# A change to a kernel

A Trainium2 kernel in raw Bass. Each change is traced through the code before it is run; then its result is given, and at the end why.

## The inputs

From the reference program:

~~~python
kernel_name = 'mk_cond_seq_d4_seqx_r4_241ec6'
~~~

The reference program's inputs, by name, type and shape:

~~~text
x: float32 [2, 1024, 288]
cond_1152: float32 [2, 288]
L0_cond_P: float32 [288, 64]
L0_cond_W: float32 [2016, 288]
L0_cond_b: float32 [2016]
L1_cond_w_adaln: float32 [288, 1728]
L1_cond_b_adaln: float32 [1728]
L1_cond_w_qkv: float32 [288, 864]
L1_cond_b_qkv: float32 [864]
L1_cond_w_proj: float32 [288, 288]
L1_cond_b_proj: float32 [288]
L1_cond_w_gate: float32 [288, 4]
L1_cond_w1: float32 [4, 288, 1152]
L1_cond_b1: float32 [4, 1152]
L1_cond_w2: float32 [4, 1152, 288]
L1_cond_b2: float32 [4, 288]
L2_cond_w_qkv: float32 [288, 864]
L2_cond_b_qkv: float32 [864]
L2_cond_w_proj: float32 [288, 288]
L2_cond_b_proj: float32 [288]
L2_cond_qn_g: float32 [18]
L2_cond_qn_b: float32 [18]
L2_cond_kn_g: float32 [18]
L2_cond_kn_b: float32 [18]
L2_cond_w1: float32 [288, 1152]
L2_cond_b1: float32 [1152]
L2_cond_w2: float32 [1152, 288]
L2_cond_b2: float32 [288]
L2_cond_w_ada: float32 [288, 1728]
L2_cond_b_ada: float32 [1728]
L3_cond_W_qkv: float32 [288, 864]
L3_cond_b_qkv: float32 [864]
L3_cond_W_proj: float32 [288, 288]
L3_cond_b_proj: float32 [288]
L3_cond_W_fc1: float32 [288, 1152]
L3_cond_b_fc1: float32 [1152]
L3_cond_W_fc2: float32 [1152, 288]
L3_cond_b_fc2: float32 [288]
L3_cond_W_ada: float32 [288, 1728]
L3_cond_b_ada: float32 [1728]
~~~

## The kernel

This version passes the check below. Parts that the changes do not touch are left out, as marked.

~~~python
from contextlib import ExitStack, contextmanager
from itertools import count
import concourse.bass as bass
from concourse import mybir
F32 = mybir.dt.float32
F32R = mybir.dt.float32r
ACT = mybir.ActivationFunctionType
ALU = mybir.AluOpType
AX = mybir.AxisListType.X
P = 128
NB, SEQ, C = 2, 1024, 288
TOK = NB * SEQ
TILES = TOK // P
TPB = SEQ // P
NH, HD = 16, 18
HP = 32
QUADS = NH // 4
NQ = NB * QUADS
CH = 512
CPB = SEQ // CH
TPC = CH // P
# ... lines 22 to 25 left out
KT = FF // P
NE = 4
RD = 64
SCALE = float(HD) ** -0.5
# ... lines 30 to 32 left out
SUMCOL = HD
@contextmanager
def signals(nc, tag):
    made = []
    def make(name):
        made.append(nc.alloc_semaphore(tag + name))
        return made[-1]
    yield make
    nc.clear_and_free_semaphores(made)
    nc.all_engine_barrier()
# ... lines 43 to 65 stand in the diff
            pool.wait_ge(made, 2)
            pool.affine_select(out=b, in_=b, compare_op=ALU.is_ge, fill=0.0,
                               base=HD - 1, pattern=[[HP, 4], [0, HP]], channel_multiplier=-1).then_inc(made, 1)
            pool.wait_ge(made, 3)
            pool.affine_select(out=b, in_=b, compare_op=ALU.is_ge, fill=0.0,
                               base=HD - 1, pattern=[[0, 4], [-1, HP]], channel_multiplier=0).then_inc(made, 1)
            pool.wait_ge(made, 4)
    center = ctx.enter_context(nc.sbuf_tensor("center", [P, P], F32))
    with nc.Block() as block:
# ... lines 75 to 81 stand in the diff
    gate_scr = nc.dram_tensor("gate_scr", (3, 2, P, NB, C), F32, kind="Internal").ap()
    rot = ctx.enter_context(nc.sbuf_tensor("rot", [RD, NB, RD], F32))
    k.update(fm=fm, gate_scr=gate_scr, rot=rot)
    with ExitStack() as ph:
        sb = lambda n, s, dt=F32: ph.enter_context(nc.sbuf_tensor("c_" + n, s, dt))
        sem = ph.enter_context(signals(nc, "c_"))
        condT = sb("condT", [96, 3, NB])
        sig = sb("sig", [96, 3, NB])
        rep = sb("rep", [96, 3, NB, P])
        wfm = sb("wfm", [96, 2, 3, 4 * CP])
# ... lines 92 to 101 left out
        small, silu_done, sig_done, rep_done = sem("small"), sem("silu"), sem("sig"), sem("rep")
        ada = [sem(f"ada{p}") for p in range(2)]
        rw = [sem(f"rw{p}") for p in range(2)]
        mm_f, mm_g, mm_v, got_f, got_g, got_v, sent = (
            sem("mm_f"), sem("mm_g"), sem("mm_v"), sem("got_f"), sem("got_g"), sem("got_v"), sem("sent"))
        block = ph.enter_context(nc.Block())
        @block.sync
        def _(sp):
# ... lines 110 to 122 left out
            for b in range(NB):
                sp.dma_start(rot[:, b, :], vrow[b:b + 1, :].rearrange("o (i j) -> o i j", i=RD)).then_inc(sent, 16)
            for l in range(3):
                sp.wait_ge(got_g, 4 * (l + 1))
                for g in range(2):
                    sp.dma_start(gate_scr[l, g], gates[l][:, g, :, :]).then_inc(sent, 16)
            sp.wait_ge(sent, 32 + 96)
# ... lines 130 to 141 left out
        def _(dve):
            dve.wait_ge(small, 16 * 9)
            dve.wait_ge(sig_done, 1)
            dve.tensor_tensor(silu[:, :, :], condT[:, :, :], sig[:, :, :], ALU.mult).then_inc(silu_done, 1)
            dve.wait_ge(silu_done, 1)
            dve.tensor_copy(rep[:, :, :, :], silu[:, :, :].unsqueeze(3).broadcast_to([96, 3, NB, P])).then_inc(rep_done, 1)
# ... lines 148 to 151 left out
            for l in range(3):
                dve.wait_ge(mm_f, l + 1)
                dve.tensor_tensor(fm[l][:, :, :, :], psf[:, l % 2, 0:FT * 4 * NB].rearrange("p (f m b) -> p f m b", f=FT, m=4),
                                  bfm[:, l, :, :].unsqueeze(3).broadcast_to([P, FT, 4, NB]), ALU.add).then_inc(got_f, 1)
# ... lines 156 to 194 left out
def rotate(nc, d, k, x):
    ident, rot = k["ident"], k["rot"]
    W = C
    with ExitStack() as ph:
        sb = lambda n, s, dt=F32: ph.enter_context(nc.sbuf_tensor("r_" + n, s, dt))
        sem = ph.enter_context(signals(nc, "r_"))
# ... lines 201 to 205 left out
        sc = sb("sc", [P, 16])
        xT = sb("xT", [96, 3, TOK])
        skew = sb("skew", [RD, 4, RD])
        ex = sb("ex", [RD, 2, 4, RD])
# ... lines 210 to 223 left out
        loaded, xloaded, dv, row, row2, sel_ok, nsq_ok, nrm_ok, upd, mm, dd, xo = (
            sem("loaded"), sem("xloaded"), sem("dve_self"), sem("row"), sem("row2"), sem("sel"), sem("nsq"), sem("nrm"),
# ... lines 226 to 234 left out
        def _(pool):
# ... lines 236 to 242 left out
            pool.affine_select(out=N1[:, 0, :], in_=A[0:RD, 0:RD], compare_op=ALU.is_gt, fill=0.0,
                               base=0, pattern=[[-1, RD]], channel_multiplier=1).then_inc(xo, 1)
# ... lines 245 to 424 left out
        sb = lambda n, s, dt=F32: ph.enter_context(nc.sbuf_tensor(tag + n, s, dt))
# ... lines 426 to 482 left out
    def transpose(self, pe, i, c):
        pe.wait_ge(self.s_xn, i * CPB + c + 1)
        pe.wait_ge(self.s_y, i * CPB + c + 1)
        for f in range(FT):
            for t in range(TPC):
                r = pe.transpose(self.psT[:, f, t * P:(t + 1) * P], self.xn[:, c, t, f * P:(f + 1) * P], self.k["ident"][:, :])
        r.then_inc(self.s_T, 1)
def project_qkv(nc, d, k, l, x, qk_scr, v_scr):
    norm = l == 1
    RING = 2 if norm else 4
    NQK = 2 * QUADS
    NM, NV = CPB * NQK, CPB * TPC
    MM0 = NM + NV
    with ExitStack() as ph:
        tag = f"q{l}_"
        sb = lambda n, s, dt=F32: ph.enter_context(nc.sbuf_tensor(tag + n, s, dt))
        sem = ph.enter_context(signals(nc, tag))
# ... lines 500 to 530 left out
        sent = [sem(f"sent{n}") for n in range(4)]
        vsent = [sem(f"vsent{n}") for n in range(2)]
        block = ph.enter_context(nc.Block())
        use = lambda i, c, w: i * (NM + NV) + c * (NQK + TPC) + w
# ... lines 535 to 582 left out
        def _(act):
# ... lines 584 to 588 left out
            act.activation(W8[:, :], raw[:, 2, :], ACT.Copy).then_inc(w_h, 1)
            act.wait_ge(small, 48 if norm else 32)
            with act.Fori(0, NB) as i:
                prep.deviation(act, i)
                for c in range(CPB):
                    act.wait_ge(mm, use(i, c + 1, 0))
                    prep.high(act, i, c, XH[:, c, :, :], X8[:, c, :])
                for c in range(CPB):
                    for n in range(NQK if not norm else NQK + 3):
                        if not norm:
                            act.wait_ge(mm, use(i, c, TPC + n) + 1 + MM0)
# ... lines 600 to 608 left out
                        if 2 <= n <= NQK + 1:
# ... lines 610 to 612 left out
                            act.activation(sdev[:, :], psV[:, :], ACT.Sqrt, bias=k["eps"][:, 1:2]).then_inc(p_dev, 1)
                        if n >= 3:
# ... lines 615 to 618 left out
                            act.activation(hst[:, m % 4, :], qn[:, m % 2, :], ACT.Identity,
                                           bias=gb[:, w + 1:w + 2], scale=gb[:, w:w + 1]).then_inc(out_h, 1)
        @block.vector
        def _(dve):
            dve.sem_inc(prep.s_y, 1)
            dve.sem_inc(freed, RING)
            if norm:
                dve.sem_inc(out_l, 2)
                dve.sem_inc(p_rdev, 1)
                dve.sem_inc(p_qn, 2)
            dve.wait_ge(small, 48 if norm else 32)
            with dve.Fori(0, NB) as i:
# ... lines 631 to 633 left out
                for c in range(CPB):
                    for t in range(TPC):
                        dve.wait_ge(mm, use(i, c, t) + 1 + MM0)
                        dve.wait_ge(vsent[t % 2], (i * (NV // 2) + (c * TPC + t) // 2 + 1) * 16)
                        dve.tensor_tensor(vst[:, t % 2, :], ps[:, t % RING, :], bv[:, :], ALU.add).then_inc(freed, 1)
                    for n in range(NQK if not norm else NQK + 3):
                        if not norm:
                            dve.wait_ge(out_h, tile(i, c, n) + 3)
                            dve.wait_ge(mm, use(i, c, TPC + n) + 1 + MM0)
                            slot_free(dve, i, c, n)
                            dve.scalar_tensor_tensor(out=lst[:, n % 4, :], in0=ps[:, (TPC + n) % RING, :],
                                                     scalar=bqk[:, n:n + 1], in1=hst[:, n % 4, :].bitcast(F32),
                                                     op0=ALU.add, op1=ALU.subtract).then_inc(freed, 1)
                            continue
                        if n < NQK:
                            dve.wait_ge(mm, use(i, c, TPC + n) + 1 + MM0)
                            dve.wait_ge(p_cen, tile(i, c, n) + 1)
                            dve.tensor_scalar(praw[:, n % 2, :], ps[:, (TPC + n) % RING, :], bqk[:, n:n + 1], None,
                                              ALU.add).then_inc(freed, 1)
                        if 2 <= n <= NQK + 1:
                            g, m = tile(i, c, n - 2), n - 2
                            w = 2 * (m // QUADS)
                            dve.wait_ge(p_dev, g + 2)
                            dve.wait_ge(p_qn, g + 2)
                            dve.reciprocal(rdev[:, :], sdev[:, :]).then_inc(p_rdev, 1)
                            dve.wait_ge(p_rdev, g + 2)
                            dve.wait_ge(out_h, g + 1)
                            dve.tensor_tensor(qn[:, m % 2, :], psC[:, m % 2, :], rdev[:, :], ALU.mult).then_inc(p_qn, 1)
                            dve.wait_ge(p_qn, g + 3)
                            dve.wait_ge(out_l, g + 1)
                            dve.tensor_scalar(qy[:, m % 2, :], qn[:, m % 2, :], gb[:, w:w + 1], gb[:, w + 1:w + 2],
                                              ALU.mult, ALU.add).then_inc(p_y, 1)
                        if n >= 3:
# ... lines 667 to 670 left out
                            dve.tensor_tensor(lst[:, m % 4, :], qy[:, m % 2, :], hst[:, m % 4, :].bitcast(F32),
                                              ALU.subtract).then_inc(out_l, 1)
        @block.tensor
        def _(pe):
            pe.sem_inc(mm, MM0)
            if norm:
                pe.sem_inc(p_cen, 2)
                pe.sem_inc(p_var, 1)
            pe.wait_ge(w_h, 1)
            pe.wait_ge(w_l, 3)
            with pe.Fori(0, NB) as i:
                for c in range(CPB):
                    prep.transpose(pe, i, c)
                for c in range(CPB):
                    pe.wait_ge(prep.s_l, i * CPB + c + 1 + CPB)
                    pe.wait_ge(prep.s_h, i * CPB + c + 1)
                    for t in range(TPC):
                        pe.wait_ge(freed, use(i, c, t) + 1)
# ... lines 689 to 691 left out
                        terms.append((X8[:, c, cols], W8[:, vw]))
                        for a, (lhs, rhs) in enumerate(terms):
                            r = pe.matmul(ps[:, t % RING, :], lhs, rhs, start=(a == 0), stop=(a == 6))
                        r.then_inc(mm, 1)
                    for n in range(NQK if not norm else NQK + 2):
                        if n < NQK:
                            pe.wait_ge(freed, use(i, c, TPC + n) + 1)
                            cols = slice(n * P, (n + 1) * P)
                            terms = [(w_[:, f, cols], x_[:, c, f, :]) for x_, w_ in ((XH, WH), (XL, WH), (XH, WL)) for f in range(2)]
                            terms.append((W8[:, cols], X8[:, c, :]))
                            for a, (lhs, rhs) in enumerate(terms):
                                r = pe.matmul(ps[:, (TPC + n) % RING, :], lhs, rhs, start=(a == 0), stop=(a == 6))
                            r.then_inc(mm, 1)
                        if norm and 1 <= n <= NQK:
                            g = tile(i, c, n - 1)
                            pe.wait_ge(freed, use(i, c, TPC + n - 1) + 1 + RING)
                            pe.wait_ge(p_qn, g + 1)
                            pe.matmul(psC[:, (n - 1) % 2, :], k["center"][:, :], praw[:, (n - 1) % 2, :],
                                      start=True, stop=True).then_inc(p_cen, 1)
                        if norm and n >= 2:
                            g = tile(i, c, n - 2)
# ... lines 713 to 724 stand in the diff
        sem = ph.enter_context(signals(nc, tag))
        qd = [sb(f"qd{p}", [P, 4, SEQ], F32R) for p in range(2)]
        kd = [sb(f"kd{p}", [P, SEQ], F32R) for p in range(2)]
        qr = [sb(f"qr{p}", [P, 4, SEQ], F32R) for p in range(2)]
        kr = [sb(f"kr{p}", [P, 4, SEQ], F32R) for p in range(2)]
        vq = [sb(f"vq{p}", [P, TPB, P]) for p in range(2)]
        probs = [sb(f"probs{p}", [P, 4, CH]) for p in range(2)]
        mx = sb("mx", [P, 4 * TPB, 2])
        mm_ = sb("mm", [P, 4 * TPB])
# ... lines 734 to 746 stand in the diff
        m_in = [sem(f"m_in{p}") for p in range(2)]
        block = ph.enter_context(nc.Block())
        f = lambda ap: ap.bitcast(F32)
        def unit(scr, n):
# ... lines 751 to 760 stand in the diff
                kk = qk_scr[b % 2, 1, bass.ds(n, 1)].rearrange("o (h e) c -> e (o h) c", h=4)
                eng.dma_start(f(qr[p][HP * b:HP * b + HD, :, :]), q[0:HD]).then_inc(r_in[p], 16)
# ... lines 763 to 770 stand in the diff
                eng.dma_start(f(qr[p][row:row + 1, 2 * half:2 * half + 2, :]).rearrange("o h (t c) -> o (h t) c", c=P),
                              f(src[:, :])).then_inc(m_in[p], 16)
# ... lines 773 to 800 stand in the diff
                    load_v(sp, n + 2, p)
# ... lines 802 to 928 stand in the diff
        sb = lambda n, s, dt=F32: ph.enter_context(nc.sbuf_tensor(tag + n, s, dt))
        sem = ph.enter_context(signals(nc, tag))
        wp = sb("wp", [P, QUADS, C])
        bp = sb("bp", [P, C])
        gate = sb("gate", [P, NB, C])
        t = sb("t", [P, 2, C])
        t2 = sb("t2", [P, 2, C])
        ps = ph.enter_context(nc.psum_tensor(tag + "ps", [P, 4, CH], F32))
        w_in, mm, freed, biased, gated, added = (
            sem("w_in"), sem("mm"), sem("freed"), sem("biased"), sem("gated"), sem("added"))
        block = ph.enter_context(nc.Block())
        @block.sync
        def _(sp):
            sp.dma_start(wp[:, :, :], d[f"wp{l}"]).then_inc(w_in, 16)
            sp.dma_start(bp[:, :], d[f"bp{l}"].partition_broadcast(P)).then_inc(w_in, 16)
            sp.dma_start(gate[:, :, :], k["gate_scr"][l, 0]).then_inc(w_in, 16)
        @block.tensor
        def _(pe):
            pe.wait_ge(w_in, 48)
            for n in range(TILES):
# ... lines 949 to 955 stand in the diff
        def _(dve):
            dve.wait_ge(w_in, 48)
            for n in range(TILES):
                dve.wait_ge(mm, n + 1)
                if n >= 2:
                    dve.wait_ge(gated, n - 1)
                dve.tensor_tensor(t[:, n % 2, :], ps[:, n % 4, 0:C], bp[:, :], ALU.add).then_inc(freed, 1)
        @block.gpsimd
        def _(pool):
            pool.wait_ge(w_in, 48)
            for n in range(TILES):
# ... lines 967 to 969 left out
                pool.tensor_tensor(t2[:, n % 2, :], t[:, n % 2, :], gate[:, n // TPB, :], ALU.mult).then_inc(gated, 1)
                pool.wait_ge(gated, n + 1)
                pool.tensor_tensor(x[:, n, :], x[:, n, :], t2[:, n % 2, :], ALU.add).then_inc(added, 1)
def feed_forward(nc, d, k, l, x):
# ... lines 974 to 977 left out
    M = CHUNKS * KT
    DN0 = 2 * M
    with ExitStack() as outer:
        tag = f"f{l}_"
        osb = lambda n, s, dt=F32: outer.enter_context(nc.sbuf_tensor(tag + n, s, dt))
# ... lines 983 to 993 left out
        with ExitStack() as ph:
            sb = lambda n, s, dt=F32: ph.enter_context(nc.sbuf_tensor(tag + n, s, dt))
            sem = ph.enter_context(signals(nc, tag))
            prep = Prep(nc, ph, sem, k, l, 1, x, tag)
            if moe:
# ... lines 999 to 1003 left out
                psG = ph.enter_context(nc.psum_tensor(tag + "psG", [P, TPB, NE], F32))
                g_in, g_mm, g_got, g_dve, g_exp = sem("g_in"), sem("g_mm"), sem("g_got"), sem("g_dve"), sem("g_exp")
# ... lines 1006 to 1016 left out
            def stack(i, c):
                at = bass.ds(i * SEQ + c * CH, CH)
                return XH[:, :, at], XL[:, :, at], X8[:, at]
            @block.gpsimd
            def _(pool):
                pool.sem_inc(prep.s_l, CPB)
# ... lines 1023 to 1027 left out
            def _(act):
# ... lines 1029 to 1033 left out
                if moe:
                    act.wait_ge(g_dve, 2)
                    act.activation(ee[:, :, :], ee[:, :, :], ACT.Exp).then_inc(g_exp, 1)
            @block.vector
            def _(dve):
                dve.sem_inc(prep.s_y, 1)
                with dve.Fori(0, NB) as i:
# ... lines 1041 to 1043 left out
                    if moe:
                        dve.wait_ge(g_mm, i + 1)
                        dve.tensor_copy(lg[:, bass.ds(i * TPB, TPB), :], psG[:, :, :]).then_inc(g_got, 1)
                if moe:
                    done = count(1)
                    dve.wait_ge(g_got, NB)
                    dve.tensor_reduce(top[:, :], lg[:, :, :], AX, ALU.max).then_inc(g_dve, 1)
                    dve.wait_ge(g_dve, next(done))
                    dve.tensor_tensor(ee[:, :, :], lg[:, :, :], top[:, :].unsqueeze(2).broadcast_to([P, TILES, NE]), ALU.subtract).then_inc(g_dve, 1)
# ... lines 1053 to 1058 left out
                    dve.tensor_reduce(cw[:, :, :], cmp[:, :, :, :], AX, ALU.add).then_inc(g_dve, 1)
# ... lines 1060 to 1063 left out
                    dve.tensor_tensor(cw[:, :, :], cw[:, :, :], ee[:, :, :], ALU.mult).then_inc(g_dve, 1)
                    dve.wait_ge(g_dve, next(done))
                    dve.tensor_reduce(top[:, :], cw[:, :, :], AX, ALU.add).then_inc(g_dve, 1)
                    dve.wait_ge(g_dve, next(done))
                    dve.reciprocal(top[:, :], top[:, :]).then_inc(g_dve, 1)
                    dve.wait_ge(g_dve, next(done))
                    dve.tensor_tensor(cw[:, :, :], cw[:, :, :], top[:, :].unsqueeze(2).broadcast_to([P, TILES, NE]), ALU.mult).then_inc(g_dve, 1)
# ... lines 1071 to 1087 left out
        with ExitStack() as ph:
            sb = lambda n, s, dt=F32: ph.enter_context(nc.sbuf_tensor(tag + n, s, dt))
            sem = ph.enter_context(signals(nc, tag))
# ... lines 1091 to 1115 left out
            def _(sp):
                if moe:
                    with sp.Fori(1, NE) as e:
                        sp.wait_ge(split, e)
                        sp.dma_start(raw1[:, :, :], d[f"w1_{l}"][bass.ds(e, 1)].rearrange("o p f n -> p (o f) n")).then_inc(raw_in, 16)
                        sp.dma_start(raw2[:, :, :], d[f"w2_{l}"][bass.ds(e, 1)].rearrange("o p f n -> p (o f) n")).then_inc(raw_in, 16)
            @block.gpsimd
            def _(pool):
                def body(e, p):
                    pool.wait_ge(raw_in, 32 * (e + 1))
                    pool.wait_ge(dn, DN0 + M * (e - 1))
                    pool.wait_ge(b_in, 16 * (2 + n_exp))
                    pool.tensor_copy(b1e[p][:, :], b1[:, bass.ds(e, 1), :].rearrange("p o n -> p (o n)"))
                    pool.tensor_copy(W1H[p][:, :, :], raw1[:, 0:2, :])
                    pool.tensor_copy(W18[p][:, :], raw1[:, 2, :])
                    pool.tensor_copy(W2H[p][:, :, :], raw2[:, :, :]).then_inc(h_ok, 1)
                    pool.wait_ge(h_ok, 4 * e + 1)
                    pool.tensor_tensor(W1L[p][:, :, :], raw1[:, 0:2, :], W1H[p][:, :, :].bitcast(F32), ALU.subtract).then_inc(h_ok, 1)
                    for n, b in enumerate((1, 3)):
                        pool.wait_ge(h_ok, 4 * e + 2 + n)
                        rows = slice(32 * b, 32 * b + 32)
                        pool.tensor_tensor(W18[p][rows, :], raw1[rows, 2, :], W18[p][rows, :].bitcast(F32), ALU.subtract).then_inc(h_ok, 1)
                    pool.wait_ge(h_ok, 4 * e + 4)
                    pool.tensor_tensor(W2L[p][:, :, :], raw2[:, :, :], W2H[p][:, :, :].bitcast(F32), ALU.subtract).then_inc(split, 1)
                experts(pool, body)
            @block.scalar
            def _(act):
                act.sem_inc(acted, GS)
                def body(e, p):
                    act.wait_ge(split, e + 1)
                    for m in range(M):
                        g = M * e + m
                        act.wait_ge(up, g + 1)
                        act.wait_ge(dn, DN0 + g - GS + 1)
                        act.wait_ge(glow, g + 1)
                        bias = b1e[p][:, m % KT:m % KT + 1]
                        act.activation(gh[:, m % GS, :], psU[:, m % GS, :], func, bias=bias)
                        act.activation(g32[:, m % GS, :], psU[:, m % GS, :], func, bias=bias).then_inc(acted, 1)
                experts(act, body)
            @block.vector
            def _(dve):
                dve.sem_inc(glow, GS)
                dve.sem_inc(taken, TPC)
                dve.wait_ge(b_in, 16 * (2 + n_exp))
                per = (1 if moe else 0) + CHUNKS * TPC * 2
                def body(e, p):
                    before = e * per + (1 if moe else 0)
                    if moe:
                        dve.tensor_copy(cwe[:, :], cw[:, :, bass.ds(e, 1)].rearrange("p t o -> p (t o)")).then_inc(me, 1)
                    def take(c):
                        dve.wait_ge(dn, DN0 + M * e + KT * (c + 1))
                        for t in range(TPC):
                            dve.tensor_tensor(tb[:, t, :], psA[:, t, 0:C], b2[:, bass.ds(e, 1), :].rearrange("p o n -> p (o n)"),
                                              ALU.add).then_inc(taken, 1)
                    def add(c, t):
                        n = c * TPC + t
                        dve.wait_ge(taken, TPC + CHUNKS * TPC * e + TPC * c + t + 1)
                        if moe and n == 0:
                            dve.wait_ge(me, before)
                        dve.scalar_tensor_tensor(
                            out=tb[:, t, :], in0=tb[:, t, :], scalar=cwe[:, n:n + 1] if moe else 1.0,
                            in1=gate[:, n // TPB, :], op0=ALU.mult, op1=ALU.mult).then_inc(me, 1)
                        dve.wait_ge(me, before + 2 * n + 1)
                        dve.tensor_tensor(x[:, n, :], x[:, n, :], tb[:, t, :], ALU.add).then_inc(me, 1)
                        dve.wait_ge(me, before + 2 * n + 2)
                    for m in range(M + 2):
                        g = M * e + m
                        if m < M:
                            dve.wait_ge(acted, g + 1 + GS)
                            dve.wait_ge(dn, DN0 + g - GS + 1)
                            dve.tensor_tensor(gl[:, m % GS, :], g32[:, m % GS, :], gh[:, m % GS, :].bitcast(F32),
                                              ALU.subtract).then_inc(glow, 1)
                        c, r = divmod(m - 2 - (KT - 1), KT)
                        if c >= 0 and r == 0:
                            take(c)
                        if c >= 0 and 1 <= r <= TPC:
                            add(c, r - 1)
                    for t in range(TPC):
                        add(CHUNKS - 1, t)
                experts(dve, body)
            @block.tensor
            def _(pe):
                pe.sem_inc(dn, DN0)
                def down(e, p, m):
                    g, c, kt = M * e + m, m // KT, m % KT
                    pe.wait_ge(glow, g + 1 + GS)
                    for t in range(TPC):
                        if kt == 0:
                            pe.wait_ge(taken, CHUNKS * TPC * e + TPC * c + t + 1)
                        cols = slice(t * P, (t + 1) * P)
                        for a, (lhs, rhs) in enumerate(((gh, W2H), (gl, W2H), (gh, W2L))):
                            r = pe.matmul(psA[:, t, 0:C], lhs[:, m % GS, cols], rhs[p][:, kt, :],
                                          start=(kt == 0 and a == 0), stop=(kt == KT - 1 and a == 2))
                    r.then_inc(dn, 1)
                def body(e, p):
                    pe.wait_ge(split, e + 1)
                    for m in range(M + 2):
                        if m < M:
                            g, c, kt = M * e + m, m // KT, m % KT
                            cols = slice(kt * P, (kt + 1) * P)
                            at = slice(c * CH, (c + 1) * CH)
                            pe.wait_ge(acted, g + 1)
                            terms = [(w_[p][:, f, cols], x_[:, f, at]) for x_, w_ in ((XH, W1H), (XL, W1H), (XH, W1L)) for f in range(2)]
                            terms.append((W18[p][:, cols], X8[:, at]))
                            for a, (lhs, rhs) in enumerate(terms):
                                r = pe.matmul(psU[:, m % GS, :], lhs, rhs, start=(a == 0), stop=(a == 6))
                            r.then_inc(up, 1)
                        if m >= 2:
                            down(e, p, m - 2)
                experts(pe, body)
def build(nc, d, out):
    with ExitStack() as ctx:
        k = {}
        consts(nc, ctx, k)
        x = ctx.enter_context(nc.sbuf_tensor("x", [P, TILES, C], F32))
        qk_scr = nc.dram_tensor("qk_scr", (2, 2, NQ, P, SEQ), F32, kind="Internal").ap()
        v_scr = nc.dram_tensor("v_scr", (NQ, TPB, P, P), F32, kind="Internal").ap()
        condition(nc, ctx, d, k)
        rotate(nc, d, k, x)
# ... lines 1235 to 1241 stand in the diff
        stored = ctx.enter_context(nc.semaphore("stored"))
        with nc.Block() as block:
            @block.sync
            def _(sp):
                sp.dma_start(out.rearrange("b s c -> (b s) c").rearrange("(t p) c -> p t c", p=P), x[:, :, :]).then_inc(stored, 16)
                sp.wait_ge(stored, 16)
_OUT = ((NB, SEQ, C), "float32")
def _layout(a):
    import numpy as np
    z = lambda *s: np.zeros(s, np.float32)
# ... lines 1252 to 1255 left out
    def heads(w, one=None):
        p = z(*w.shape[:-1], NH, HP)
        p[..., :HD] = w.reshape(*w.shape[:-1], NH, HD)
        if one:
            p[..., SUMCOL] = 1.0
        return p.reshape(*w.shape[:-1], NH * HP)
# ... lines 1262 to 1280 left out
    for l, nm in enumerate(names):
# ... lines 1282 to 1290 left out
        d[f"bqk{l}"] = np.ascontiguousarray(np.concatenate([bq, bk]).reshape(2 * QUADS, P).T)
        d[f"bv{l}"] = heads(bqkv[2], True)
        wp = z(NH, HP, C)
        wp[:, :HD] = a[nm["p"]].reshape(NH, HD, C)
        d[f"wp{l}"] = np.ascontiguousarray(wp.reshape(QUADS, P, C).transpose(1, 0, 2))
# ... lines 1296 to 1304 left out
    g = z(4, 4, HP)
# ... lines 1306 to 1324 left out
~~~

## The check

Each version is built for the chip and then run in the instruction-level simulator with its race detector on. The run must end, and the outputs must be finite and agree with the reference within bounds. A version can fail by a data race, a semaphore race, a deadlock, NaN or inf, wrong values, a read of memory that it has not written, or a refusal by the build. The simulator fills memory that was never written with NaN and refuses most reads of bytes that still belong to an earlier tile.

## Change 1, to the kernel above

~~~diff
--- before.py
+++ after.py
@@ -43,23 +43,22 @@
 def consts(nc, ctx, out):
     ident = ctx.enter_context(nc.sbuf_tensor("ident", [P, P], F32))
     blocks = ctx.enter_context(nc.sbuf_tensor("blocks", [P, P], F32))
-    sumsel = ctx.enter_context(nc.sbuf_tensor("sumsel", [P, P], F32))
+    sumrow = ctx.enter_context(nc.sbuf_tensor("sumrow", [P, 4], F32))
     eps = ctx.enter_context(nc.sbuf_tensor("eps", [P, 2], F32))
     made = ctx.enter_context(nc.semaphore("const_made"))
     with nc.Block() as block:
         @block.gpsimd
         def _(pool):
             pool.memset(ident[:, :], 0.0)
-            pool.memset(sumsel[:, :], 0.0)
+            pool.memset(sumrow[:, :], 0.0)
             pool.memset(eps[:, 0:1], LN_EPS)
             pool.memset(eps[:, 1:2], QK_EPS)
             pool.memset(blocks[:, :], 1.0 / HD).then_inc(made, 1)
             pool.wait_ge(made, 1)
             pool.affine_select(out=ident[:, :], in_=ident[:, :], compare_op=ALU.not_equal, fill=1.0,
                                base=0, pattern=[[-1, P]], channel_multiplier=1)
-            v = sumsel[:, :].rearrange("p (a m) -> p a m", a=4)
-            pool.affine_select(out=v, in_=v, compare_op=ALU.not_equal, fill=1.0,
-                               base=-SUMCOL, pattern=[[-HP, 4], [0, HP]], channel_multiplier=1)
+            pool.affine_select(out=sumrow[:, :], in_=sumrow[:, :], compare_op=ALU.not_equal, fill=1.0,
+                               base=-SUMCOL, pattern=[[-HP, 4]], channel_multiplier=1)
             b = blocks[:, :].rearrange("p (a m) -> p a m", a=4)
             pool.affine_select(out=b, in_=b, compare_op=ALU.is_ge, fill=0.0,
                                base=0, pattern=[[-HP, 4], [0, HP]], channel_multiplier=1).then_inc(made, 1)
@@ -75,7 +74,7 @@
         @block.vector
         def _(dve):
             dve.tensor_tensor(center[:, :], ident[:, :], blocks[:, :], ALU.subtract)
-    out.update(ident=ident, blocks=blocks, sumsel=sumsel, eps=eps, center=center)
+    out.update(ident=ident, blocks=blocks, sumrow=sumrow, eps=eps, center=center)
 def condition(nc, ctx, d, k):
     silu = ctx.enter_context(nc.sbuf_tensor("siluT", [96, 3, NB], F32))
     fm = [ctx.enter_context(nc.sbuf_tensor(f"fm{l}", [P, FT, 4, NB], F32)) for l in range(3)]
@@ -713,12 +712,28 @@
                             pe.wait_ge(p_sq, g + 1)
                             pe.wait_ge(p_dev, g + 1)
                             pe.matmul(psV[:, :], k["blocks"][:, :], sq[:, :], start=True, stop=True).then_inc(p_var, 1)
+RING = 3
+EARLY = 18
+def ring_plan(find, ahead):
+    seq = []
+    if find:
+        seq += [("max", e) for e in range(EARLY, NMX)]
+        seq.insert(NMX // 2 + 4 - EARLY, ("turn", 0))
+        early = [("max2", e) for e in range(EARLY if ahead else 0)]
+        early.insert(4, ("turn", 1))
+        seq += early
+    steps = [seq[len(seq) * s // NS:len(seq) * (s + 1) // NS] for s in range(NS)]
+    for half, s in ((1, 1), (0, TPB + 1)):
+        steps[s].append(("sums", half))
+        steps[s + 1].append(("spread", half))
+    return steps
+NS = 2 * TPB
+NMX = 4 * TPB * 2
+WIDTH = lambda kind: 2 if kind == "turn" else 1
+UNIT_USES = NMX + 2 * 2 + 4
+FIRST_USES = NMX + 2 * 2 + EARLY
+assert UNIT_USES % RING == 0 and EARLY % RING == 0
 def attend(nc, d, k, l, qk_scr, v_scr, oT):
-    NS = 2 * TPB
-    NMX = 4 * TPB * 2
-    USES = NMX + 2
-    TURN = (40, USES - 1)
-    RING = 3
     with ExitStack() as ph:
         tag = f"a{l}_"
         sb = lambda n, s, dt=F32: ph.enter_context(nc.sbuf_tensor(tag + n, s, dt))
@@ -734,13 +749,13 @@
         mh = [sb(f"mh{p}", [2 * TPB, P], F32R) for p in range(2)]
         ml = [sb(f"ml{p}", [2 * TPB, P], F32R) for p in range(2)]
         u = sb("u", [P, CH])
-        rs = sb("rs", [P, CH])
+        inv = sb("inv", [P, TPC, 4])
         psS = ph.enter_context(nc.psum_tensor(tag + "psS", [P, 4, CH], F32))
         psO = ph.enter_context(nc.psum_tensor(tag + "psO", [P, CH], F32))
         psM = ph.enter_context(nc.psum_tensor(tag + "psM", [P, RING, CH], F32))
-        zeroed, mx_ready, mx_free, comb, mh_ok, sc, ex, pv, u_ok, bc, rec, o_ok = (
-            sem("zeroed"), sem("mx_ready"), sem("mx_free"), sem("comb"), sem("mh_ok"), sem("sc"),
-            sem("ex"), sem("pv"), sem("u_ok"), sem("bc"), sem("rec"), sem("o_ok"))
+        zero_d, zeroed, ring_ready, ring_free, comb, mh_ok, sc, ex, pv, u_ok, inv_ok, o_ok = (
+            sem("zero_d"), sem("zeroed"), sem("ring_ready"), sem("ring_free"), sem("comb"), sem("mh_ok"), sem("sc"),
+            sem("ex"), sem("pv"), sem("u_ok"), sem("inv_ok"), sem("o_ok"))
         d_in = [sem(f"d_in{p}") for p in range(2)]
         r_in = [sem(f"r_in{p}") for p in range(2)]
         v_in = [sem(f"v_in{p}") for p in range(2)]
@@ -751,10 +766,10 @@
             return scr[bass.ds(n, 1)].rearrange("o p c -> p (o c)")
         def load_d(eng, n, p):
             q, kk = qk_scr[0, 0], qk_scr[0, 1]
+            eng.dma_start(f(kd[p][:, :]), unit(kk, n)).then_inc(d_in[p], 16)
             for h in range(4):
                 r = slice(HP * h, HP * h + HD)
                 eng.dma_start(f(qd[p][r, h, :]), unit(q[:, r, :], n)).then_inc(d_in[p], 16)
-            eng.dma_start(f(kd[p][:, :]), unit(kk, n)).then_inc(d_in[p], 16)
         def load_r(eng, n, p):
             for b in range(4):
                 q = qk_scr[b // 2, 0, bass.ds(n, 1)].rearrange("o (h e) c -> e (o h) c", h=4)
@@ -763,8 +778,7 @@
                 eng.dma_start(f(kr[p][HP * b:HP * b + HD + 1, :, :]), kk[0:HD + 1]).then_inc(r_in[p], 16)
         def load_v(eng, n, p):
             eng.dma_start(vq[p][:, :, :], v_scr[bass.ds(n, 1)].rearrange("o t p c -> p (o t) c")).then_inc(v_in[p], 16)
-        def load_m(eng, n, p, half):
-            eng.wait_ge(mx_free, RING + USES * n + TURN[half] + 1)
+        def load_m(eng, p, half):
             for b in range(4):
                 src = (mh if b < 2 else ml)[half]
                 row = HP * b + HD
@@ -773,28 +787,53 @@
         def iterations(eng, body):
             with eng.Fori(0, NQ // 2 - 1) as i:
                 for p in range(2):
-                    body(i * 2 + p, i, p, True, True)
-            for p in range(2):
-                body(NQ - 2 + p, NQ // 2 - 1, p, False, p == 0)
+                    body(i * 2 + p, i, p, FIRST_USES + (i * 2 + p) * UNIT_USES, True, True)
+            start = FIRST_USES + (NQ - 2) * UNIT_USES
+            body(NQ - 2, NQ // 2 - 1, 0, start, True, False)
+            body(NQ - 1, NQ // 2 - 1, 1, start + UNIT_USES - EARLY, False, False)
+        def uses(find, ahead):
+            at, steps = 0, []
+            for step in ring_plan(find, ahead):
+                steps.append([])
+                for kind, e in step:
+                    steps[-1].append((kind, e, at, (FIRST_USES + at) % RING))
+                    at += WIDTH(kind)
+            return steps
+        first = [("max", e) for e in range(NMX)]
+        first.insert(NMX // 2 + 4, ("turn", 0))
+        first += [("max2", e) for e in range(EARLY)]
+        first.insert(NMX + 1 + 4, ("turn", 1))
+        opening, at = [], 0
+        for kind, e in first:
+            opening.append((kind, e, at, at % RING))
+            at += WIDTH(kind)
+        assert at == FIRST_USES
+        opening_turn = [a for kind, e, a, b in opening if kind == "turn"]
+        END = FIRST_USES + (NQ - 1) * UNIT_USES - EARLY + 4
         @block.sync
         def _(sp):
+            sp.wait_ge(zero_d, 1)
+            load_d(sp, 0, 0)
             sp.wait_ge(zeroed, 1)
-            for p in range(2):
-                load_d(sp, p, p)
+            load_d(sp, 1, 1)
+            sp.wait_ge(zeroed, 3)
             load_r(sp, 0, 0)
             load_v(sp, 0, 0)
+            sp.wait_ge(zeroed, 5)
             load_r(sp, 1, 1)
             load_v(sp, 1, 1)
             for half in range(2):
-                load_m(sp, 0, 0, half)
-            def body(n, i, p, load, find):
-                if load:
-                    sp.wait_ge(mx_ready, USES * (n + 1))
+                sp.wait_ge(ring_free, RING + opening_turn[half] + 2)
+                load_m(sp, 0, half)
+            def body(n, i, p, start, find, ahead):
+                if ahead:
+                    sp.wait_ge(ring_ready, start)
                     load_d(sp, n + 2, p)
-                if find:
-                    for half in range(2):
-                        load_m(sp, n + 1, 1 - p, half)
-                if load:
+                turns = {e: a for step in uses(find, ahead) for kind, e, a, b in step if kind == "turn"}
+                for half in turns:
+                    sp.wait_ge(ring_free, RING + start + turns[half] + 2)
+                    load_m(sp, 1 - p, half)
+                if ahead:
                     sp.wait_ge(sc, 2 * NS * (n + 1))
                     load_r(sp, n + 2, p)
                     sp.wait_ge(pv, 2 + NS * (n + 1))
@@ -802,127 +841,154 @@
             iterations(sp, body)
         @block.gpsimd
         def _(pool):
-            for t in (*qd, *qr, *kr):
-                r = pool.memset(t[:, :, :].bitcast(F32), 0.0)
-            r.then_inc(zeroed, 1)
-            pool.sem_inc(o_ok, 1)
-            def body(n, i, p, load, find):
-                for half in range(2):
-                    pool.wait_ge(rec, 2 * n + half + 2)
-                    pool.tensor_tensor(oT[:, bass.ds(n, 1), half * CH:(half + 1) * CH].rearrange("p o c -> p (o c)"),
-                                       u[:, :], rs[:, :], ALU.mult).then_inc(o_ok, 1)
-            iterations(pool, body)
+            pool.memset(u[:, :], 1.0).then_inc(u_ok, 1)
+            pool.memset(f(qd[1][:, :, :]), 0.0).then_inc(zeroed, 1)
+            for p in range(2):
+                pool.memset(f(qr[p][:, :, :]), 0.0).then_inc(zeroed, 1)
+                pool.memset(f(kr[p][:, :, :]), 0.0).then_inc(zeroed, 1)
         @block.scalar
         def _(act):
             act.sem_inc(ex, 2)
-            def body(n, i, p, load, find):
-                for s in range(NS):
-                    for pr in range(2):
-                        act.wait_ge(sc, 2 * NS * n + 2 * s + pr + 1)
-                        act.wait_ge(pv, NS * n + s + 1)
-                        act.activation(probs[s % 2][:, 2 * pr:2 * pr + 2, :], psS[:, 2 * pr:2 * pr + 2, :],
-                                       ACT.Exp, scale=SCALE).then_inc(ex, 1)
-                    if s in (TPB, NS - 1):
-                        half = s // (NS - 1)
-                        act.wait_ge(pv, 2 + NS * n + TPB * (half + 1))
-                        act.wait_ge(o_ok, 2 * n + half + 1)
-                        act.activation(u[:, :], psO[:, :], ACT.Copy).then_inc(u_ok, 1)
+            def exps(n, s):
+                for pr in range(2):
+                    act.wait_ge(sc, 2 * NS * n + 2 * s + pr + 1)
+                    act.wait_ge(pv, NS * n + s + 1)
+                    act.activation(probs[s % 2][:, 2 * pr:2 * pr + 2, :], psS[:, 2 * pr:2 * pr + 2, :],
+                                   ACT.Exp, scale=SCALE).then_inc(ex, 1)
+            def take(n, half):
+                act.wait_ge(pv, 2 + NS * n + TPB * (half + 1))
+                act.wait_ge(o_ok, 2 * n + half + 1)
+                act.activation(u[:, :], psO[:, :], ACT.Copy).then_inc(u_ok, 1)
+            exps(0, 0)
+            def body(n, i, p, start, find, ahead):
+                for s in range(1, NS):
+                    exps(n, s)
+                    if s == TPB:
+                        take(n, 0)
+                if find:
+                    exps(n + 1, 0)
+                take(n, 1)
             iterations(act, body)
         @block.vector
         def _(dve):
-            dve.sem_inc(mx_free, RING)
-            dve.sem_inc(rec, 1)
-            def find_max(m, j0, j1, sent=None):
-                for j in range(j0, j1):
-                    dve.wait_ge(mx_ready, USES * m + j + 1)
-                    if j in TURN:
-                        half = TURN.index(j)
-                        src = psM[0:2 * TPB, j % RING, 0:P]
-                        if half == 0 and sent:
-                            sent()
-                        dve.tensor_scalar(mh[half][:, :], src, -1.0, None, ALU.mult).then_inc(mh_ok, 1)
-                        dve.wait_ge(mh_ok, 2 * m + half + 1)
-                        dve.scalar_tensor_tensor(out=ml[half][:, :], in0=src, scalar=-1.0, in1=f(mh[half][:, :]),
-                                                 op0=ALU.mult, op1=ALU.subtract).then_inc(mx_free, 1)
-                        continue
-                    e = j - (j > TURN[0])
-                    if e == 0 and sent:
-                        dve.wait_ge(comb, 2 * m)
-                    dve.tensor_reduce(mx[:, e // 2, e % 2:e % 2 + 1], psM[:, j % RING, :], AX, ALU.max).then_inc(mx_free, 1)
+            dve.memset(f(qd[0][:, :, :]), 0.0).then_inc(zero_d, 1)
+            dve.sem_inc(ring_free, RING)
+            def serve(kind, e, use, bank, m, n, sent=None):
+                dve.wait_ge(ring_ready, use + WIDTH(kind))
+                if kind == "max":
+                    dve.tensor_reduce(mx[:, e // 2, e % 2:e % 2 + 1], psM[:, bank, :], AX, ALU.max).then_inc(ring_free, 1)
                     if (e + 1) % (NMX // 2) == 0:
                         half = e // (NMX // 2)
                         cols = slice(half * 2 * TPB, (half + 1) * 2 * TPB)
-                        dve.wait_ge(mx_free, RING + USES * m + j + 1)
+                        dve.wait_ge(ring_free, RING + use + 1)
                         dve.tensor_tensor(mm_[:, cols], mx[:, cols, 0], mx[:, cols, 1], ALU.max).then_inc(comb, 1)
-            def invert(n, half):
-                dve.wait_ge(bc, 2 * n + half + 1)
-                dve.wait_ge(o_ok, 2 * n + half + 1)
-                dve.reciprocal(rs[:, :], psO[:, :]).then_inc(rec, 1)
-            find_max(0, 0, USES)
-            def body(n, i, p, load, find):
+                elif kind == "turn":
+                    src = psM[0:2 * TPB, bank, 0:P]
+                    if sent and e == 0:
+                        sent()
+                    dve.tensor_scalar(mh[e][:, :], src, -1.0, None, ALU.mult).then_inc(mh_ok, 1)
+                    dve.wait_ge(mh_ok, 2 * m + e + 1)
+                    dve.scalar_tensor_tensor(out=ml[e][:, :], in0=src, scalar=-1.0, in1=f(mh[e][:, :]),
+                                             op0=ALU.mult, op1=ALU.subtract).then_inc(ring_free, 2)
+                elif kind == "sums":
+                    dve.reciprocal(inv[:, :, :], psM[:, bank, 0:TPC * 4].rearrange("p (t h) -> p t h", h=4)).then_inc(inv_ok, 1)
+                    dve.wait_ge(inv_ok, 2 * n + 2 - e)
+                    dve.sem_inc(ring_free, 1)
+                else:
+                    dve.wait_ge(u_ok, 2 * n + 2 - e)
+                    dve.tensor_tensor(oT[:, bass.ds(n + 1 - e, 1), e * CH:(e + 1) * CH].rearrange("p o c -> p (o c)"),
+                                      u[:, :], psM[:, bank, :], ALU.mult).then_inc(o_ok, 1)
+                    dve.wait_ge(o_ok, 2 * n + 2 - e)
+                    dve.sem_inc(ring_free, 1)
+            for kind, e, use, bank in opening:
+                if kind == "max2" and e == 0:
+                    dve.wait_ge(comb, 2)
+                serve("max" if kind == "max2" else kind, e, use, bank, 0, 0)
+            def body(n, i, p, start, find, ahead):
                 sent = lambda: dve.wait_ge(m_in[p], 128 * (i + 1))
-                mid = 50
-                if find:
-                    find_max(n + 1, 0, mid, sent)
-                invert(n, 0)
-                if find:
-                    find_max(n + 1, mid, USES, sent)
-                invert(n, 1)
+                for step in uses(find, ahead):
+                    for kind, e, at, bank in step:
+                        if kind == "max2" and e == 0:
+                            dve.wait_ge(comb, 2 * (n + 2))
+                        serve("max" if kind == "max2" else kind, e, start + at, bank, n + 1, n, sent)
             iterations(dve, body)
+            serve("sums", 1, END, END % RING, None, NQ)
+            serve("spread", 1, END + 1, (END + 1) % RING, None, NQ)
         @block.tensor
         def _(pe):
             pe.sem_inc(pv, 2)
-            def find_max(m, pm, j0, j1):
-                for j in range(j0, min(j1, USES)):
-                    pe.wait_ge(mx_free, USES * m + j + 1)
-                    if j in TURN:
-                        half = TURN.index(j)
-                        pe.wait_ge(comb, 2 * m + half + 1)
-                        pe.transpose(psM[0:2 * TPB, j % RING, 0:P], mm_[:, half * 2 * TPB:(half + 1) * 2 * TPB],
-                                     k["ident"][:, :]).then_inc(mx_ready, 1)
-                        continue
-                    e = j - (j > TURN[0])
+            def fill(kind, e, use, bank, m, pm, n):
+                pe.wait_ge(ring_free, use + 1)
+                if kind == "max":
                     h, t, kh = e // (2 * TPB), e // 2 % TPB, e % 2
-                    pe.matmul(psM[:, j % RING, :], qd[pm][:, h, t * P:(t + 1) * P], kd[pm][:, kh * CH:(kh + 1) * CH],
-                              start=True, stop=True).then_inc(mx_ready, 1)
+                    pe.matmul(psM[:, bank, :], qd[pm][:, h, t * P:(t + 1) * P], kd[pm][:, kh * CH:(kh + 1) * CH],
+                              start=True, stop=True).then_inc(ring_ready, 1)
+                elif kind == "turn":
+                    pe.wait_ge(comb, 2 * m + e + 1)
+                    pe.transpose(psM[0:2 * TPB, bank, 0:P], mm_[:, e * 2 * TPB:(e + 1) * 2 * TPB],
+                                 k["ident"][:, :]).then_inc(ring_ready, 2)
+                elif kind == "sums":
+                    pe.wait_ge(u_ok, 2 * n + 2 - e)
+                    for t in range(TPC):
+                        r = pe.matmul(psM[:, bank, 4 * t:4 * t + 4], u[:, t * P:(t + 1) * P], k["sumrow"][:, :],
+                                      start=True, stop=True)
+                    r.then_inc(ring_ready, 1)
+                else:
+                    pe.wait_ge(inv_ok, 2 * n + 2 - e)
+                    for t in range(TPC):
+                        for h in range(4):
+                            r = pe.matmul(psM[HP * h:HP * (h + 1), bank, t * P:(t + 1) * P],
+                                          inv[:, t, h:h + 1].broadcast_to([P, HP]), k["ident"][:, :], start=True, stop=True)
+                    r.then_inc(ring_ready, 1)
+            def scores(n, p, s, pr):
+                half, kt = s // TPB, s % TPB
+                pe.wait_ge(ex, 2 * NS * n + 2 * s + pr + 1)
+                for h in (2 * pr, 2 * pr + 1):
+                    r = pe.matmul(psS[:, h, :], kr[p][:, h, kt * P:(kt + 1) * P],
+                                  qr[p][:, h, half * CH:(half + 1) * CH], start=True, stop=True)
+                r.then_inc(sc, 1)
             def pv_step(n, i, p, s):
                 half, kt = s // TPB, s % TPB
                 if s == 0:
                     pe.wait_ge(v_in[p], 16 * (i + 1))
                 if kt == 0:
-                    pe.wait_ge(rec, 2 * n + half + 1)
+                    pe.wait_ge(u_ok, 2 * n + half + 1)
                 pe.wait_ge(ex, 2 + 2 * NS * n + 2 * s + 2)
                 for h in range(4):
                     r = pe.matmul(psO[HP * h:HP * (h + 1), :], vq[p][:, kt, HP * h:HP * (h + 1)], probs[s % 2][:, h, :],
                                   start=(kt == 0), stop=(kt == TPB - 1))
                 r.then_inc(pv, 1)
-            def spread(n, half):
-                pe.wait_ge(u_ok, 2 * n + half + 1)
-                pe.matmul(psO[:, :], k["sumsel"][:, :], u[:, :], start=True, stop=True).then_inc(bc, 1)
-            pe.wait_ge(d_in[0], 80)
-            find_max(0, 0, 0, USES)
-            def body(n, i, p, load, find):
+            def loaded(n, i, p):
                 pe.wait_ge(r_in[p], 128 * (i + 1))
                 pe.wait_ge(m_in[p], 128 * (i + 1))
-                if find:
-                    pe.wait_ge(d_in[1 - p], 80 * (i + 1 + p))
+            pe.wait_ge(d_in[0], 80)
+            for kind, e, use, bank in opening:
+                if kind == "max2" and e == 0:
+                    pe.wait_ge(d_in[1], 80)
+                fill("max" if kind == "max2" else kind, e, use, bank, 0, int(kind == "max2"), 0)
+            loaded(0, 0, 0)
+            for pr in range(2):
+                scores(0, 0, 0, pr)
+            def body(n, i, p, start, find, ahead):
+                plan = uses(find, ahead)
                 for s in range(NS):
-                    half, kt = s // TPB, s % TPB
+                    if s == NS - 1 and find:
+                        loaded(n + 1, i + p, 1 - p)
+                    cut = len(plan[s]) // 2
                     for pr in range(2):
-                        pe.wait_ge(ex, 2 * NS * n + 2 * s + pr + 1)
-                        for h in (2 * pr, 2 * pr + 1):
-                            r = pe.matmul(psS[:, h, :], kr[p][:, h, kt * P:(kt + 1) * P],
-                                          qr[p][:, h, half * CH:(half + 1) * CH], start=True, stop=True)
-                        r.then_inc(sc, 1)
-                        if find:
-                            find_max(n + 1, 1 - p, 5 * s + 2 * pr, 5 * s + 2 + 3 * pr)
-                    if s == TPB + 1:
-                        spread(n, 0)
-                    if s:
-                        pv_step(n, i, p, s - 1)
-                pv_step(n, i, p, NS - 1)
-                spread(n, 1)
+                        if s < NS - 1:
+                            scores(n, p, s + 1, pr)
+                        elif find:
+                            scores(n + 1, 1 - p, 0, pr)
+                        for kind, e, at, bank in plan[s][cut * pr:cut if pr == 0 else None]:
+                            if kind == "max2" and e == 0:
+                                pe.wait_ge(d_in[p], 80 * (i + 2))
+                            fill("max" if kind == "max2" else kind, e, start + at, bank, n + 1,
+                                 p if kind == "max2" else 1 - p, n)
+                    pv_step(n, i, p, s)
             iterations(pe, body)
+            fill("sums", 1, END, END % RING, None, None, NQ)
+            fill("spread", 1, END + 1, (END + 1) % RING, None, None, NQ)
 def project_out(nc, d, k, l, x, oT):
     with ExitStack() as ph:
         tag = f"p{l}_"
@@ -949,7 +1015,7 @@
                 if n >= 4:
                     pe.wait_ge(freed, n - 3)
                 for q in range(QUADS):
-                    o = oT[:, n // TPB * QUADS + q, n % TPB * P:(n % TPB + 1) * P]
+                    o = oT[:, 1 + n // TPB * QUADS + q, n % TPB * P:(n % TPB + 1) * P]
                     r = pe.matmul(ps[:, n % 4, 0:C], o, wp[:, q, :], start=(q == 0), stop=(q == QUADS - 1))
                 r.then_inc(mm, 1)
         @block.vector
@@ -1235,7 +1301,7 @@
         for l in range(3):
             project_qkv(nc, d, k, l, x, qk_scr, v_scr)
             with ExitStack() as att:
-                oT = att.enter_context(nc.sbuf_tensor(f"oT{l}", [P, NQ, SEQ], F32))
+                oT = att.enter_context(nc.sbuf_tensor(f"oT{l}", [P, NQ + 1, SEQ], F32))
                 attend(nc, d, k, l, qk_scr, v_scr, oT)
                 project_out(nc, d, k, l, x, oT)
             feed_forward(nc, d, k, l, x)
~~~

### Trace

1. Hunks in order.
 - `consts`: `sumsel` [P,P] becomes `sumrow` [P,4].
 - `ring_plan` and the module constants: NS=16, NMX=64, RING=3, UNIT_USES=72, FIRST_USES=86.
 - `attend` storage: `rs` goes, `inv` comes; semaphores `ring_ready/ring_free/inv_ok/zero_d` appear.
 - `load_d` puts `kd` first; `load_m` loses its wait.
 - `uses` and the opening list are new, and `iterations` and the sync body are rewritten.
 - Pool keeps only memsets. ACT exponentiates step 0 of the next unit early. DVE takes the multiplication into `oT`. PE issues scores one step ahead and adds `sums` and `spread` to the psM ring.
 - `project_out` reads `oT` at 1+..., and `oT` has NQ+1 slots.

2. `sumrow`: memset 0 comes before `made` 1, and the select follows that wait. The value is p-18-32a, so 1.0 lands at p=18+32a. The printed diff leaves no read of `sumsel`. The closing Block publishes the bytes.

3. Space. `oT` is 36864 B, qd+qr+kr 98304, kd 8192, vq 8192, probs 16384, mx/mm/mh/ml/u/inv 4544, x 18432, constants and rot about 2.1 KB. The total is near 193 KB of about 208 KiB (212992 B). PSUM is 4+1+3 = 8 banks. Both fit.

4. Ring arithmetic. Opening: 64 max + 18 max2 + two turns of width 2 = 86. Turn 0 is use 36, turn 1 is use 70. A full body has 46+18 max, 4 for turns and 4 for sums/spread = 72. Body 6 has 54, body 7 has 4. The last start is 86+432+54 = 572, and END = 86+504-18+4 = 576, equal to 572+4. The steps 72 and 54 are multiples of 3, so the static bank `(FIRST_USES + at) % RING` holds in every trip.

5. Can PE overwrite a bank still being read? `pe.wait_ge(ring_free, use + 1)` with 3 initial credits means use-3 is served. A turn adds 2 on both sides. For turn use 36 (bank 0), use 38 (bank 2) needs 39, so use 35 is served; use 39 (bank 0) needs 40, reached only when the turn's second DVE read adds 2. The skipped bank is not touched. DVE and PE walk the same list, and `cut` splits each step without loss.

6. Is `dve.sem_inc(ring_free, 1)` early? It follows a wait on `inv_ok` or `o_ok` raised by the reading instruction itself, at exactly 2n+1 or 2n+2. The read has completed by then.

7. Sums and spread. The first matmul has lhsT `u[:, t*P:...]` and rhs `sumrow`, so out[token,h] is row 18+32h of `u`, the column sum. `inv[:, t, h:h+1]` broadcast to 32 columns against `ident` gives out[m,token]=inv[token]. Outputs start at partitions 0,32,64,96, legal column tiles. Each matmul is a whole group with start=True, so no partial sum is lost when bits clear; the Trainium skill's PSUM page ties the clear to bank and quadrant and says data stays. DVE reads columns 0:16 and then all 512, all written. The multiply has one PSUM input.

8. Dummy unit -1. Pool sets `u` to 1.0 and `u_ok` to 1. PE sums at step 1 of n=0 needs 1, giving sums of 1 and inv of 1. Spread writes slot 0, half 1, finite and unread. `o_ok` becomes 1, exactly what `take(0,0)` wants. Could ACT's increment stand in for Pool's on `u_ok`? ACT waits for `o_ok` 1, which follows both PE's and DVE's waits for 1. It cannot.

9. Counts over units. take(n,0) makes `u_ok` 2n+2, take(n,1) 2n+3; sums half 1 in body n wants 2n+1, half 0 wants 2n+2, the tail wants 17 = 2*7+3. `u` is overwritten only after `o_ok` from the spread that read it. Slot n+1-e gives unit n-1 slot n and unit n slot n+1; the tail writes slot 8 of 9, and `project_out` starts at slot 1.

10. `inv` reuse: the next reciprocal waits for `ring_ready` of later sums, raised after the earlier spread matmuls. The skill's TensorE page states that matmuls complete in program order.

11. Scores ahead. Scores(n,s+1,pr) waits ex ≥ 32n+2(s+1)+pr+1; with 2 initial credits that is exps(s,pr) done, so the psS pair is free. exps(n,s) wants pv ≥ 16n+s+1, pv steps through s-2, freeing probs[s%2]. At the seam, ACT runs exps(n+1,0) before take(n,1). PE's scores(n+1,0) precede pv_step(n,15), whose own exps(n,15) are already past ACT. Then take gets pv 2+16(n+1), and pv_step(n+1,0) waits for u_ok 2n+3. No cycle.

12. Mid-body: take(n,0) needs pv steps 0..7, and PE reaches step 8 with those issued; pv_step 8 waits for u_ok 2n+2. Sums 0 comes at step 9, spread 0 at step 10, before take(n,1) needs o_ok 2n+2.

13. Early maxima. Does max2 for unit n+2 overwrite `mx` still being combined? DVE waits comb ≥ 2(n+2), both combs of unit n+1. `mm_` half 0 is rewritten at e=31 of the next unit, after turn 0 was served; half 1 at e=63, after turn 1. With ahead False, turn 1 directly follows e=63 and its comb needs nothing more from PE.

14. Loads. `load_d(n+2,p)` waits ring_ready ≥ start, at which all maxima of unit n are complete; PE waits d_in[p] ≥ 80(i+2), 80 initially plus 80 per body. The removed d_in[1-p] wait is covered by the previous body's max2 wait or the opening's 80. `loaded(n+1,i+p,1-p)` gives count i for p=0 and i+1 for p=1. `load_m` into qr[1-p] follows the sc ≥ 32n wait of the previous sync body. Turn 0 waits for the old m DMAs before rewriting mh/ml.

15. Zeroing: DVE clears qd[0] before load_d 0. Pool's five counts are qd1,qr0,kr0,qr1,kr1; thresholds 1,3,5 match the loads. Does turn 1 arrive before `loaded` at s=15? It is item 51 of 66, in step 12. Yes.

16. Every suspicion has been answered. The riskiest new access is the psM ring carrying width-2 turns, sums and spreads, closed by `pe.wait_ge(ring_free, use + 1)` with the matching increments. What remains is builder acceptance of an increment of 2 and of a zero-step stationary operand, which no printed rule plainly refuses: the skill's overview does say compute semaphores step by 1, though `sem_inc` of larger amounts already stands here. The forecast is a pass.

Verdict before the run: it passes the check (chance of passing: 84 in 100).

### Result

The version deadlocked.

~~~text
DeadlockException: Deadlock detected!
simulate(): machine quiescent with 9 timeline(s) still parked — deadlock:
  Core 0: DVE waits for PE, PE waits for SP, SP waits for DVE.
  The program has branches, so an instruction said to be still to come may never run.
  Core 0: DVE is stuck at I-4285 (TensorReduce, kernel.py:879): a0_ring_ready (Sem103) is 568 and must be >= 569. PE I-6010 (Matmult, kernel.py:924) would add 1, but comes 3 instructions after I-6006, where PE is stuck; 8 more instructions would add to it.
  Core 0: PE is stuck at I-6006 (EventSemaphore, just before kernel.py:947): a0_m_in1 (Sem120) is 448 and must be >= 512. SP I-2665 (DMACopy, kernel.py:785) would add 16, but SP is stuck at it; 3 more instructions would add to it.
  Core 0: SP is stuck at I-2665 (DMACopy, kernel.py:785): a0_ring_free (Sem104) is 571 and must be >= 575. DVE I-4285 (TensorReduce, kernel.py:879) would add 1, but DVE is stuck at it; 8 more instructions would add to it.
  Core 0: PL is stuck at I-6283 (EventSemaphore, just before kernel.py:41): barrier_Pool_Activation_PE_DVE_SP_gather (Sem96) is 0 and must be >= 4. SP I-6280 (Drain, just after kernel.py:785) would add 1, but comes 5 instructions after I-2665, where SP is stuck; 127 more instructions would add to it.
  Core 0: ACT is stuck at I-3217 (EventSemaphore, jus
~~~

## Trying a fix

The message, cut in ACT's line, closes a ring: DVE lacks `ring_ready` 569, PE waits for `m_in1` 512, SP for `ring_free` 575. This is body 6, with `find` true and `ahead` false; `start` is 518, and 575 = 3+518+52+2, so SP awaits turn 1 at use 52. Without early maxima the sequence has 48 items, three a step, and turn 1 is item 47, in step 15. PE calls `loaded(n + 1, ...)` before filling that step. Trace step 15 checked only the 66-item plan. The line dividing `seq` by `NS` set it off. A repair must fill turn 1 before step 15. Packing the short plan into twelve steps does so for PE and DVE alike and keeps the early scores; the other plans and the opening lack the slip.

~~~diff
--- before.py
+++ after.py
@@ -723,5 +723,6 @@
         early.insert(4, ("turn", 1))
         seq += early
-    steps = [seq[len(seq) * s // NS:len(seq) * (s + 1) // NS] for s in range(NS)]
+    span = NS if ahead else NS - 4
+    steps = [seq[len(seq) * s // span:len(seq) * (s + 1) // span] for s in range(NS)]
     for half, s in ((1, 1), (0, TPB + 1)):
         steps[s].append(("sums", half))
~~~

Four items a step put turn 1 in step 11, after `spread` 0, so its use stays 52 and SP can load before PE waits at step 15. Slices past the end are empty; body 6 still has 54 uses, and banks follow the same list on both engines. No storage is added. Body 7 and the tail have not run yet; their counts reach 576 and `u_ok` 17, so a hidden second fault is the remaining risk. Chance of passing: 90 in 100.

The patched version passed the check.

The run confirms that the packed plan ends the deadlock and that body 7, the tail and the other layers pass; it was not run on a chip. The patch cures the fault: no wait is added. It deals the maxima of body 6's last four steps out to earlier steps. The sentence above that a repair must fill turn 1 before step 15 is too strict: in that body `loaded(...)`, with the early `scores(n + 1, ...)` behind it, could instead follow the fill of `plan[NS - 1]`, which no run tested. The 576 above is the count at which the tail starts; the tail's two uses take `ring_ready` to 578.

## Why change 1 failed

The deciding rule is in the code: a wait must not stand before the same engine's work that leads to its increments. Before the change PE waited for `m_in` at the head of the next body, after `find_max(n + 1, ...)` had run to its end, so turn 1 always came first. The Trainium skill's page on debugging hangs names unsatisfiable semaphore waits as a cause, so a chip would hang too (not run).

The trace in hindsight. Step 15 went wrong. It asked the right question and answered "It is item 51 of 66, in step 12. Yes." That is zero-based index 51 of the list with `ahead` True, and it was assumed to hold for body 6 too. The call `body(NQ - 2, NQ // 2 - 1, 0, start, True, False)` shows otherwise.

Step 4 had already counted 54 uses for body 6, and step 13 had noted that with `ahead` False turn 1 directly follows e=63. Neither fact was carried to the slicing.

Step 11's "No cycle" tested ACT against PE and left out SP and `m_in`. Step 16's claim that every suspicion had been answered was therefore false. Its worry over an increment of 2 and a zero-step stationary operand did not come true: the build accepted both, and the patched version passed.

To carry over. When one function deals work into steps for several flag combinations, compute the step of each producing item for every combination, the second-to-last body included, and compare it with the step at whose head its result is awaited.
